# A change to a kernel

A Trainium2 kernel in Tile for eight cores. Each change is traced through the code before it is run; then its result is given, and at the end why.

## The inputs

From the reference program:

~~~python
kernel_name = 'mk_macaron_d1_jaxref_r8_d34b66'
~~~

The reference program's inputs, by name, type and shape, before any split over the cores:

~~~text
L0_attn_hidden_states: bfloat16 [1, 2048, 512]
L0_attn_Wq: bfloat16 [4096, 512]
L0_attn_Wk: bfloat16 [1024, 512]
L0_attn_Wv: bfloat16 [1024, 512]
L0_attn_Wo: bfloat16 [512, 4096]
L0_attn_Wg: bfloat16 [4096, 512]
L0_attn_Win: bfloat16 [32, 512]
L0_attn_dt_bias: bfloat16 [32]
L0_attn_A_log_bias: bfloat16 [32]
L0_attn_gnorm_w: bfloat16 [128]
L0_ffn_router_weight: bfloat16 [64, 512]
L0_ffn_router_bias: bfloat16 [64]
L0_ffn_expert_bias: bfloat16 [64, 512]
~~~

## The kernel

This version passes the check below.

~~~python
import numpy as np
import ml_dtypes
import concourse.bass as bass
import concourse.tile as tile
from concourse import mybir
BF = mybir.dt.bfloat16
F32 = mybir.dt.float32
ACT = mybir.ActivationFunctionType
ALU = mybir.AluOpType
PSUM = bass.MemoryType.PSUM
DRAM = bass.MemoryType.DRAM
GROUPS = [list(range(8))]
CORES = ("core_a", "core_b", "hbm")
P = 128
HID = 512
L = 2048
NCH = 16
NH = 4
def input_shard_spec():
    return {
        "L0_attn_Wq": (CORES, None),
        "L0_attn_Wk": (CORES, None),
        "L0_attn_Wv": (CORES, None),
        "L0_attn_Wg": (CORES, None),
        "L0_attn_Win": (CORES, None),
        "L0_attn_dt_bias": (CORES,),
        "L0_attn_A_log_bias": (CORES,),
        "L0_attn_Wo": (None, CORES),
    }
def _tables():
    inv = 1.0 / 10000.0 ** (np.arange(0, P, 2, dtype=np.float32) / P)
    ang = np.arange(L, dtype=np.float32)[None, :] * inv.astype(np.float32)[:, None]
    cos = np.concatenate([np.cos(ang), np.cos(ang)], 0)
    sin = np.concatenate([-np.sin(ang), np.sin(ang)], 0)
    idx = np.arange(P)
    b16 = lambda a: np.ascontiguousarray(a.astype(ml_dtypes.bfloat16))
    sel = np.zeros((P, 8, P), np.float32)
    for n in range(8):
        for s in range(8):
            for t in range(16):
                sel[s * 16 + t, n, n * 16 + t] = 1.0
    return dict(
        cs=b16(np.stack([cos, sin], 1)),
        ident=b16(np.eye(P)),
        ident32=np.eye(P, dtype=np.float32),
        ones=b16(np.full((P, P), 1.0 / P)),
        sel=b16(sel),
        tri=(idx[:, None] <= idx[None, :]).astype(np.float32),
        one32=np.ones((P, P), np.float32),
        mask=np.where(idx[None, :] >= idx[:, None], 0.0, -1e30).astype(np.float32),
    )
def kernel(tc: tile.TileContext, ins: dict, outs: list) -> None:
    from contextlib import ExitStack
    nc = tc.nc
    out = outs[0]
    x_d = ins["L0_attn_hidden_states"]
    with ExitStack() as es:
        const = es.enter_context(tc.tile_pool(name="const", bufs=1))
        big = es.enter_context(tc.tile_pool(name="big", bufs=1))
        work = es.enter_context(tc.tile_pool(name="work", bufs=2))
        small = es.enter_context(tc.tile_pool(name="small", bufs=4))
        psum = es.enter_context(tc.tile_pool(name="psum", bufs=1, space=PSUM))
        dram = es.enter_context(tc.tile_pool(name="dram", bufs=1, space=DRAM))
        def pst(tag, bufs, shape=(P, 512), dt=F32):
            return psum.tile(list(shape), dt, name="ps_" + tag, tag=tag, bufs=bufs)
        pid = nc.sync.partition_id()
        xv = x_d.rearrange("o (a n r t) h -> (o r) a n t h", a=2, n=8, r=8, t=16)
        xb = []
        for a in range(2):
            t = big.tile([P, HID], BF, name=f"xb{a}")
            nc.sync.dma_start(
                out=t[:],
                in_=xv[bass.ds(pid, 1), a].rearrange("o n t h -> (o n) t h"),
            )
            xb.append(t)
        tab = _tables()
        def load_const(name, dt):
            arr = tab[name]
            d = nc.inline_tensor(arr, name=f"c_{name}")
            t = const.tile(list(arr.shape), dt, name=name)
            nc.scalar.dma_start(out=t[:], in_=d[:])
            return t
        ident = load_const("ident", BF)
        rw = const.tile([64, HID], BF, name="rw")
        nc.sync.dma_start(out=rw[:], in_=ins["L0_ffn_router_weight"][:, :])
        eb = const.tile([64, HID], BF, name="eb")
        nc.sync.dma_start(out=eb[:], in_=ins["L0_ffn_expert_bias"][:, :])
        rb = const.tile([1, 64], BF, name="rb")
        nc.sync.dma_start(out=rb[:], in_=ins["L0_ffn_router_bias"][:].unsqueeze(0))
        onesrow = const.tile([1, P], BF, name="onesrow")
        nc.vector.memset(onesrow[:], 1.0)
        eps = const.tile([P, 1], F32, name="eps")
        nc.vector.memset(eps[:], 1e-5)
        def load_w(key, rows):
            nt = rows // P
            tag = {"Wq": "ktok", "Wg": "vtok"}.get(key, "raw_" + key)
            t = big.tile([P, nt, HID], BF, name="raw_" + key, tag=tag)
            nc.sync.dma_start(
                out=t[:], in_=ins["L0_attn_" + key].rearrange("(a p) h -> p a h", p=P)
            )
            return t
        win = const.tile([NH, HID], BF, name="raw_Win")
        nc.sync.dma_start(out=win[:], in_=ins["L0_attn_Win"][:, :])
        wv = load_w("Wv", 128)
        wk = load_w("Wk", 128)
        wg = load_w("Wg", 512)
        wq = load_w("Wq", 512)
        wo = load_w("Wo", 512)
        dtb = const.tile([P, NH], BF, name="dtb")
        nc.sync.dma_start(out=dtb[:], in_=ins["L0_attn_dt_bias"][:].partition_broadcast(P))
        alog = const.tile([P, NH], BF, name="alog")
        nc.sync.dma_start(
            out=alog[:], in_=ins["L0_attn_A_log_bias"][:].partition_broadcast(P)
        )
        gw = const.tile([P, 1], BF, name="gw")
        nc.sync.dma_start(out=gw[:], in_=ins["L0_attn_gnorm_w"][:].unsqueeze(1))
        tri = load_const("tri", F32)
        one32 = load_const("one32", F32)
        ident32 = load_const("ident32", F32)
        mask = load_const("mask", F32)
        ones = load_const("ones", BF)
        cs_t = load_const("cs", BF)
        sel = load_const("sel", BF)
        rwT = const.tile([P, 4, 64], BF, name="rwT")
        pt = pst("proj", 2, (P, 4, 64), BF)
        for kt in range(4):
            nc.tensor.transpose(pt[:, kt, :], rw[:, kt * P : (kt + 1) * P], ident[:64, :64])
        nc.vector.tensor_copy(rwT[:], pt[:])
        def ln_stats(src, nm):
            st = small.tile([P, 6], F32, name="st", tag="st")
            nc.vector.bn_stats(st[:], src)
            mv = small.tile([P, 2], F32, name="mv", tag="mv")
            nc.vector.bn_aggr(mv[:], st[:])
            rs = small.tile([P, 1], F32, name="rs", tag="rs")
            nc.scalar.activation(rs[:], mv[:, 1:2], ACT.Ln, bias=eps[:])
            nc.scalar.activation(rs[:], rs[:], ACT.Exp, scale=-0.5)
            return mv, rs
        def normed_T(src, mv, rs, dst):
            h = work.tile([P, HID], BF, name="h", tag="h")
            nc.vector.tensor_scalar(
                h[:], src, mv[:, 0:1], rs[:], op0=ALU.subtract, op1=ALU.mult
            )
            p = pst("proj", 2, (P, 4, P), BF)
            for kt in range(4):
                nc.tensor.transpose(p[:, kt, :], h[:, kt * P : (kt + 1) * P], ident[:])
            nc.vector.tensor_copy(dst, p[:])
        def ffn(src, dst):
            mv, rs = ln_stats(src, "f")
            hT = work.tile([P, 4, P], BF, name="hT", tag="hT")
            normed_T(src, mv, rs, hT[:])
            pl = pst("proj", 2, (P, 64))
            for kt in range(4):
                nc.tensor.matmul(pl[:], hT[:, kt, :], rwT[:, kt, :], start=kt == 0, stop=False)
            nc.tensor.matmul(pl[:], onesrow[:], rb[:], start=False, stop=True)
            m8 = small.tile([P, 8], F32, name="m8", tag="m8")
            nc.vector.max(m8[:], pl[:])
            nm = small.tile([P, 1], F32, name="nm", tag="nm")
            nc.vector.tensor_scalar(nm[:], m8[:, 0:1], -1.0, None, op0=ALU.mult)
            ex = small.tile([P, 64], F32, name="ex", tag="ex")
            z = small.tile([P, 1], F32, name="z", tag="z")
            nc.scalar.activation(ex[:], pl[:], ACT.Exp, bias=nm[:], accum_out=z[:])
            w = small.tile([P, 64], BF, name="w", tag="w")
            ws = small.tile([P, 1], F32, name="ws", tag="ws")
            nc.vector.scalar_tensor_tensor(
                w[:], pl[:], m8[:, 7:8], ex[:], op0=ALU.is_ge, op1=ALU.mult, accum_out=ws[:]
            )
            pw = pst("proj", 2, (64, P), BF)
            nc.tensor.transpose(pw[:], w[:], ident[:])
            wT = small.tile([64, P], BF, name="wT", tag="wT")
            nc.scalar.copy(wT[:], pw[:])
            pm = pst("proj", 2)
            nc.tensor.matmul(pm[:], wT[:], eb[:], start=True, stop=True)
            s2 = small.tile([P, 1], F32, name="s2", tag="s2")
            nc.vector.tensor_scalar(z[:], z[:], 2.0, None, op0=ALU.mult)
            nc.vector.reciprocal(s2[:], z[:])
            u = small.tile([P, 1], F32, name="u", tag="u")
            nc.vector.scalar_tensor_tensor(
                u[:], ws[:], s2[:], rs[:], op0=ALU.mult, op1=ALU.mult
            )
            c = small.tile([P, 1], F32, name="c", tag="c")
            nc.vector.tensor_scalar(c[:], mv[:, 0:1], u[:], -1.0, op0=ALU.mult, op1=ALU.mult)
            nc.vector.tensor_scalar(u[:], u[:], 1.0, None, op0=ALU.add)
            t = work.tile([P, HID], F32, name="t", tag="fft", bufs=1)
            nc.vector.tensor_scalar(t[:], src, u[:], c[:], op0=ALU.mult, op1=ALU.add)
            nc.vector.scalar_tensor_tensor(
                dst, pm[:], s2[:], t[:], op0=ALU.mult, op1=ALU.add
            )
        def exchange(dst, src, pattern, repeat):
            with tc.collective(replica_groups=GROUPS, shared_outs=[dst], sems=1) as cc:
                (recv,) = cc.sems
                kw = dict(repeat=pattern) if repeat else dict(rearrange=pattern)
                inc = cc.remote_dma_broadcast_einops(dst, src, remote_sem=recv, **kw)
                cc.wait_inc(recv, inc, acquire=[dst])
        x1 = []
        every = []
        for a in range(2):
            t = big.tile([P, HID], F32, name=f"x1_{a}")
            ffn(xb[a][:], t[:])
            x1.append(t)
            mv, rs = ln_stats(t[:], "n")
            hn = work.tile([P, 4, P], BF, name="hn", tag="hn")
            normed_T(t[:], mv, rs, hn[:])
            ev = big.tile([P, 8, 4, P], BF, name=f"ev{a}", tag=f"ev{a}")
            exchange(ev[:], hn[:], "R p k f -> S p R k f", True)
            hc = big.tile([P, 4, 8, P], BF, name=f"hc{a}")
            for kt in range(4):
                nc.vector.tensor_copy(
                    hc[:, kt].rearrange("p n (r t) -> p n r t", r=8),
                    ev[:, :, kt, :].rearrange("p r (n t) -> p n r t", n=8),
                )
            every.append(hc)
        def wT4(dst, srcs, scale=None):
            p = pst("proj", 2, (P, 4, P), BF)
            for i, s in enumerate(srcs):
                nc.tensor.transpose(p[:, i, :], s, ident[:])
            if scale is None:
                nc.scalar.copy(dst, p[:])
            else:
                nc.vector.tensor_scalar(dst, p[:], scale, None, op0=ALU.mult)
        sl = lambda i: slice(i * P, (i + 1) * P)
        wvT = const.tile([P, 4, 132], BF, name="wvT")
        wT4(wvT[:, :, 0:P], [wv[:, 0, sl(k)] for k in range(4)])
        pw_ = pst("proj", 2, (P, 4, NH), BF)
        for kt in range(4):
            nc.tensor.transpose(pw_[:, kt, :], win[:, sl(kt)], ident[:NH, :NH])
        nc.vector.tensor_copy(wvT[:, :, P : P + NH], pw_[:])
        wkT = const.tile([P, 4, P], BF, name="wkT")
        wT4(wkT[:], [wk[:, 0, sl(k)] for k in range(4)])
        wgT = const.tile([P, NH, 4, P], BF, name="wgT")
        wqT = const.tile([P, NH, 4, P], BF, name="wqT")
        woT = const.tile([P, NH, HID], BF, name="woT")
        for h in range(NH):
            wT4(wgT[:, h], [wg[:, h, sl(k)] for k in range(4)])
        for h in range(NH):
            wT4(wqT[:, h], [wq[:, h, sl(k)] for k in range(4)])
        gw32 = const.tile([P, 1], F32, name="gw32")
        nc.vector.tensor_copy(gw32[:], gw[:])
        for h in range(NH):
            wT4(
                woT[:, h, :].rearrange("p (a b) -> p a b", a=4),
                [wo[:, k, sl(h)] for k in range(4)],
                gw32[:],
            )
        nA = const.tile([P, NH], F32, name="nA")
        nc.scalar.activation(nA[:], alog[:], ACT.Exp)
        nc.vector.tensor_scalar(nA[:], nA[:], -1.0, None, op0=ALU.mult)
        gate, qT, qe, vw, dec = {}, {}, {}, {}, {}
        ktok = big.tile([P, NCH, P], BF, name="ktok", tag="ktok")
        vtok = big.tile([P, NCH, P], BF, name="vtok", tag="vtok")
        bcol = big.tile([P, NCH, NH], F32, name="bcol")
        cdec = big.tile([P, NCH, NH], F32, name="cdec")
        wcol = big.tile([P, NCH, NH], F32, name="wcol")
        def grp(g, kt):
            n0 = (g % 2) * 4
            return every[g // 2][:, kt, n0 : n0 + 4, :]
        def v_dt(half):
            ev = every[half]
            zt = small.tile([P, 8, NH], F32, name="zt", tag="zt", bufs=2)
            for n2 in range(4):
                p = pst("proj", 2, (P, 2, 256))
                for j in range(2):
                    n = n2 * 2 + j
                    for kt in range(4):
                        nc.tensor.matmul(
                            p[:, j, 0:132],
                            ev[:, kt, n, :],
                            wvT[:, kt, :],
                            start=kt == 0,
                            stop=kt == 3,
                        )
                c0 = half * 8 + n2 * 2
                nc.scalar.copy(vtok[:, c0 : c0 + 2, :], p[:, :, 0:P])
                nc.vector.tensor_tensor(
                    zt[:, n2 * 2 : n2 * 2 + 2, :],
                    p[:, :, P : P + NH],
                    dtb[:].unsqueeze(1).broadcast_to([P, 2, NH]),
                    op=ALU.add,
                )
            s32 = lambda nm: small.tile([P, 8, NH], F32, name=nm, tag=nm, bufs=2)
            na = s32("na")
            nc.vector.scalar_tensor_tensor(
                na[:], zt[:], -1.0, zt[:], op0=ALU.mult, op1=ALU.min
            )
            nc.scalar.activation(na[:], na[:], ACT.Exp)
            nc.scalar.activation(na[:], na[:], ACT.Ln, bias=1.0)
            dt = s32("dt")
            nc.vector.scalar_tensor_tensor(
                dt[:], zt[:], 0.0, na[:], op0=ALU.max, op1=ALU.add
            )
            g = s32("g")
            nc.vector.tensor_tensor(
                g[:], dt[:], nA[:].unsqueeze(1).broadcast_to([P, 8, NH]), op=ALU.mult
            )
            pg = pst("proj", 2, (P, 2, 32))
            gf = g[:].rearrange("p a b -> p (a b)")
            nc.tensor.matmul(pg[:, 0, :], tri[:], gf, start=True, stop=True)
            nc.tensor.matmul(pg[:, 1, :], one32[:], gf, start=True, stop=True)
            G = s32("G")
            Gf = G[:].rearrange("p a b -> p (a b)")
            nc.vector.tensor_copy(Gf, pg[:, 0, :])
            hs = slice(half * 8, half * 8 + 8)
            nc.scalar.activation(
                cdec[:, hs, :].rearrange("p a b -> p (a b)"), pg[:, 1, :], ACT.Exp
            )
            nc.vector.tensor_scalar(dt[:], dt[:], 1e-18, None, op0=ALU.max)
            nc.scalar.activation(dt[:], dt[:], ACT.Ln)
            nc.vector.tensor_tensor(bcol[:, hs, :], dt[:], G[:], op=ALU.subtract)
            wl = s32("wl")
            nc.vector.tensor_tensor(
                wl[:].rearrange("p a b -> p (a b)"),
                pg[:, 1, :],
                bcol[:, hs, :].rearrange("p a b -> p (a b)"),
                op=ALU.add,
            )
            nc.scalar.activation(wcol[:, hs, :], wl[:], ACT.Exp)
            pr = pst("proj", 2, (32, P))
            nc.tensor.transpose(pr[:], Gf, ident32[:])
            grow = small.tile([32, P], F32, name="grow", tag="grow", bufs=2)
            nc.vector.tensor_copy(grow[:], pr[:])
            erow = small.tile([32, P], BF, name="erow", tag="erow", bufs=2)
            nc.scalar.activation(erow[:], pr[:], ACT.Exp)
            gd = dram.tile([32, P], F32, name=f"gd{half}")
            ed = dram.tile([32, P], BF, name=f"ed{half}")
            nc.sync.dma_start(out=gd[:], in_=grow[:])
            nc.sync.dma_start(out=ed[:], in_=erow[:])
            return gd, ed
        def bcast(c, gd, ed):
            rs = slice((c % 8) * 4, (c % 8) * 4 + 8)
            Gb = work.tile([P, 8 * P], F32, name="Gb", tag="Gb")
            eGb = work.tile([P, 8 * P], BF, name="eGb", tag="eGb")
            nc.sync.dma_start(
                out=Gb[:], in_=gd[rs, :].rearrange("a b -> (a b)").partition_broadcast(P)
            )
            nc.sync.dma_start(
                out=eGb[:], in_=ed[rs, :].rearrange("a b -> (a b)").partition_broadcast(P)
            )
            v = lambda t: t[:].rearrange("p (n h i) -> p n h i", n=2, h=NH)
            return v(Gb), v(eGb)
        def gates(g):
            gate[g] = big.tile([P, NH, 512], BF, name="gate", tag="gate", bufs=3)
            for h in range(NH):
                p = pst("proj", 2)
                for kt in range(4):
                    nc.tensor.matmul(
                        p[:], wgT[:, h, kt, :], grp(g, kt), start=kt == 0, stop=kt == 3
                    )
                nc.scalar.activation(
                    gate[g][:, h, :], p[:], ACT.Silu
                )
        def qk(g):
            raw = work.tile([P, NH + 1, 512], BF, name="raw", tag="raw")
            sw = work.tile([P, NH + 1, 512], BF, name="sw", tag="sw", bufs=1)
            for h in (4, 0, 1, 2, 3):
                p = pst("proj", 2)
                for kt in range(4):
                    w = wkT[:, kt, :] if h == 4 else wqT[:, h, kt, :]
                    nc.tensor.matmul(p[:], w, grp(g, kt), start=kt == 0, stop=kt == 3)
                nc.scalar.copy(raw[:, h, :], p[:])
            nc.sync.dma_start(out=sw[0:64], in_=raw[64:128])
            nc.sync.dma_start(out=sw[64:128], in_=raw[0:64])
            gs = slice(g * 512, (g + 1) * 512)
            bc = lambda i: cs_t[:, i, gs].unsqueeze(1).broadcast_to([P, NH + 1, 512])
            nc.vector.tensor_tensor(raw[:], raw[:], bc(0), op=ALU.mult)
            nc.vector.tensor_tensor(sw[:], sw[:], bc(1), op=ALU.mult)
            qT[g] = big.tile([P, NH + 1, 512], BF, name="qT", tag="qT", bufs=3)
            nc.vector.tensor_tensor(qT[g][:], raw[:], sw[:], op=ALU.add)
            p = pst("proj", 2, (P, 4, P), BF)
            for j in range(4):
                nc.tensor.transpose(
                    p[:, j, :], qT[g][:, NH, sl(j)], ident[:]
                )
            nc.scalar.copy(ktok[:, g * 4 : g * 4 + 4, :], p[:])
        def decays(c, Gb, eGb):
            n = c % 2
            gm = work.tile([P, NH, P], F32, name="gm", tag="gm")
            nc.gpsimd.tensor_tensor(
                gm[:], Gb[:, n], mask[:].unsqueeze(1).broadcast_to([P, NH, P]), op=ALU.add
            )
            dec[c] = big.tile([P, NH, P], BF, name="dec", tag="dec", bufs=6)
            vw[c] = big.tile([P, NH, P], BF, name="vw", tag="vw", bufs=4)
            qe[c] = big.tile([P, NH, P], BF, name="qe", tag="qe", bufs=4)
            for h in range(NH):
                nc.scalar.activation(
                    dec[c][:, h, :], gm[:, h, :], ACT.Exp, bias=bcol[:, c, h : h + 1]
                )
            nc.gpsimd.tensor_tensor(
                vw[c][:],
                vtok[:, c, :].unsqueeze(1).broadcast_to([P, NH, P]),
                wcol[:, c, :].unsqueeze(2).broadcast_to([P, NH, P]),
                op=ALU.mult,
            )
            nc.vector.tensor_tensor(
                qe[c][:],
                qT[c // 4][:, 0:NH, sl(c % 4)],
                eGb[:, n],
                op=ALU.mult,
            )
        S32 = big.tile([P, NH, P], F32, name="S32")
        recv = [big.tile([P, 8, HID], BF, name=f"recv{a}") for a in range(2)]
        state = {}
        def chunk(c):
            cs = sl(c % 4)
            qt = qT[c // 4]
            ps = pst("s", 1, (P, NH, P))
            nc.tensor.matmul(ps[:], qt[:, NH, cs], qt[:, 0:NH, cs], start=True, stop=True)
            sd = work.tile([P, NH, P], BF, name="sd", tag="sd")
            nc.vector.tensor_tensor(sd[:], ps[:], dec[c][:], op=ALU.mult)
            py = pst("y", 2, (P, NH, P))
            nc.tensor.matmul(py[:], vtok[:, c, :], sd[:], start=True, stop=c == 0)
            if c > 0:
                sb = state["S"]
                for h in range(NH):
                    nc.tensor.matmul(
                        py[:, h, :], sb[:, h, :], qe[c][:, h, :], start=False, stop=h == NH - 1
                    )
            if c < NCH - 1:
                pc = pst("c", 1, (P, NH, P))
                nc.tensor.matmul(pc[:], ktok[:, c, :], vw[c][:], start=True, stop=True)
                if c == 0:
                    nc.vector.tensor_copy(S32[:], pc[:])
                else:
                    for h in range(NH):
                        nc.vector.scalar_tensor_tensor(
                            S32[:, h, :],
                            S32[:, h, :],
                            cdec[:, c, h : h + 1],
                            pc[:, h, :],
                            op0=ALU.mult,
                            op1=ALU.add,
                        )
                sb = work.tile([P, NH, P], BF, name="sb", tag="sb")
                nc.scalar.copy(sb[:], S32[:])
                state["S"] = sb
            sq = work.tile([P, NH, P], BF, name="sq", tag="sq")
            nc.scalar.activation(sq[:], py[:], ACT.Square)
            pss = pst("ss", 1, (P, NH, P))
            nc.tensor.matmul(pss[:], ones[:], sq[:], start=True, stop=True)
            lt = work.tile([P, NH, P], F32, name="lt", tag="lt", bufs=1)
            nc.scalar.activation(lt[:], pss[:], ACT.Ln, bias=eps[:])
            rr = work.tile([P, NH, P], BF, name="rr", tag="rr")
            nc.scalar.activation(rr[:], lt[:], ACT.Exp, scale=-0.5)
            yg = work.tile([P, NH, P], BF, name="yg", tag="yg")
            nc.vector.tensor_tensor(yg[:], py[:], gate[c // 4][:, :, cs], op=ALU.mult)
            nc.vector.tensor_tensor(yg[:], yg[:], rr[:], op=ALU.mult)
            po = pst("o", 1)
            for h in range(NH):
                nc.tensor.matmul(
                    po[:], yg[:, h, :], woT[:, h, :], start=h == 0, stop=h == NH - 1
                )
            if c % 2 == 0:
                state["o"] = work.tile([P, 2, HID], BF, name="ob", tag="ob")
            ob = state["o"]
            nc.scalar.copy(ob[:, c % 2, :], po[:])
            if c % 2 == 1:
                n = c % 8
                exchange(
                    recv[c // 8][:, n - 1 : n + 1, :], ob[:], "R (S t) c f -> S (R t) c f", False
                )
        fin = [big.tile([P, 8, HID], BF, name=f"fin{a}", tag=f"ev{a}") for a in range(2)]
        ov = out.rearrange("o (a n r t) h -> (o a) n t r h", a=2, n=8, r=8, t=16)
        def finish(a):
            pa = pst("proj", 2)
            for n in range(8):
                nc.tensor.matmul(pa[:], sel[:, n, :], recv[a][:, n, :], start=n == 0, stop=n == 7)
            x2 = work.tile([P, HID], F32, name="x2", tag="x2", bufs=1)
            nc.vector.tensor_tensor(x2[:], pa[:], x1[a][:], op=ALU.add)
            ob = work.tile([P, HID], BF, name="fo", tag="fo", bufs=1)
            ffn(x2[:], ob[:])
            exchange(fin[a][:], ob[:], "R p f -> S p R f", True)
            for n in range(8):
                nc.sync.dma_start(out=ov[a, n], in_=fin[a][n * 16 : (n + 1) * 16])
        gb = [None, None]
        for half in range(2):
            gb[half] = v_dt(half)
            gates(half * 2)
            gates(half * 2 + 1)
            qk(half * 2)
            qk(half * 2 + 1)
            for c in range(half * 8, half * 8 + 8):
                if c % 2 == 0:
                    bb = bcast(c, *gb[half])
                decays(c, *bb)
                chunk(c)
        finish(0)
        finish(1)
~~~

## The check

Each version is built for the chip and then run in the instruction-level simulator with its race detector on. The run must end, and the outputs must be finite and agree with the reference within bounds. A version can fail by a data race, a semaphore race, a deadlock, NaN or inf, wrong values, a read of memory that it has not written, or a refusal by the build. The simulator fills memory that was never written with NaN and refuses most reads of bytes that still belong to an earlier tile. Tile gives a tile its slot at its first write; tiles of one tag take their slots in the order in which the code first writes them, while other ready work may be reordered; a deadlock over slots is found when the kernel is built. The race detector takes semaphore waits and drains, with what follows from them, as order. Queue order serves between TensorE's matmuls and transposes, except in the row-tile case below; on another engine it does not order a compute instruction's write after an earlier compute instruction's read, whatever the distance. It also counts as data races, when nothing orders them, two engines on one PSUM bank and 32-partition quadrant, reads included; two matmuls from different row tiles of one tiling mode into one bank and quadrant; and two Pool instructions in which different Q7 cores both read or both write the same 16 partitions, the cores being counted from each operand's start partition. A wait on an engine's compute instruction covers its earlier compute instructions. Most reads of SBUF or PSUM bytes last written under another tensor's name are refused, padding included.

## Change 1, to the kernel above

~~~diff
--- before.py
+++ after.py
@@ -63,6 +63,7 @@
         dram = es.enter_context(tc.tile_pool(name="dram", bufs=1, space=DRAM))
         def pst(tag, bufs, shape=(P, 512), dt=F32):
             return psum.tile(list(shape), dt, name="ps_" + tag, tag=tag, bufs=bufs)
+        nc.scalar.preload_act_table_set("natural_log_exp_and_others")
         pid = nc.sync.partition_id()
         xv = x_d.rearrange("o (a n r t) h -> (o r) a n t h", a=2, n=8, r=8, t=16)
         xb = []
@@ -78,7 +79,7 @@
             arr = tab[name]
             d = nc.inline_tensor(arr, name=f"c_{name}")
             t = const.tile(list(arr.shape), dt, name=name)
-            nc.scalar.dma_start(out=t[:], in_=d[:])
+            nc.gpsimd.dma_start(out=t[:], in_=d[:])
             return t
         ident = load_const("ident", BF)
         rw = const.tile([64, HID], BF, name="rw")
@@ -93,8 +94,8 @@
         nc.vector.memset(eps[:], 1e-5)
         def load_w(key, rows):
             nt = rows // P
-            tag = {"Wq": "ktok", "Wg": "vtok"}.get(key, "raw_" + key)
-            t = big.tile([P, nt, HID], BF, name="raw_" + key, tag=tag)
+            tag = {"Wq": "ktok", "Wg": "vtok", "Wo": "gate"}.get(key, "raw_" + key)
+            t = big.tile([P, nt, HID], BF, name="raw_" + key, tag=tag, bufs=4 if tag == "gate" else 1)
             nc.sync.dma_start(
                 out=t[:], in_=ins["L0_attn_" + key].rearrange("(a p) h -> p a h", p=P)
             )
@@ -145,7 +146,11 @@
                 nc.tensor.transpose(p[:, kt, :], h[:, kt * P : (kt + 1) * P], ident[:])
             nc.vector.tensor_copy(dst, p[:])
         def ffn(src, dst):
+            for _ in ffn_steps(src, dst):
+                pass
+        def ffn_steps(src, dst):
             mv, rs = ln_stats(src, "f")
+            yield
             hT = work.tile([P, 4, P], BF, name="hT", tag="hT")
             normed_T(src, mv, rs, hT[:])
             pl = pst("proj", 2, (P, 64))
@@ -159,6 +164,7 @@
             ex = small.tile([P, 64], F32, name="ex", tag="ex")
             z = small.tile([P, 1], F32, name="z", tag="z")
             nc.scalar.activation(ex[:], pl[:], ACT.Exp, bias=nm[:], accum_out=z[:])
+            yield
             w = small.tile([P, 64], BF, name="w", tag="w")
             ws = small.tile([P, 1], F32, name="ws", tag="ws")
             nc.vector.scalar_tensor_tensor(
@@ -167,7 +173,7 @@
             pw = pst("proj", 2, (64, P), BF)
             nc.tensor.transpose(pw[:], w[:], ident[:])
             wT = small.tile([64, P], BF, name="wT", tag="wT")
-            nc.scalar.copy(wT[:], pw[:])
+            nc.vector.tensor_copy(wT[:], pw[:])
             pm = pst("proj", 2)
             nc.tensor.matmul(pm[:], wT[:], eb[:], start=True, stop=True)
             s2 = small.tile([P, 1], F32, name="s2", tag="s2")
@@ -185,14 +191,17 @@
             nc.vector.scalar_tensor_tensor(
                 dst, pm[:], s2[:], t[:], op0=ALU.mult, op1=ALU.add
             )
-        def exchange(dst, src, pattern, repeat):
-            with tc.collective(replica_groups=GROUPS, shared_outs=[dst], sems=1) as cc:
-                (recv,) = cc.sems
-                kw = dict(repeat=pattern) if repeat else dict(rearrange=pattern)
-                inc = cc.remote_dma_broadcast_einops(dst, src, remote_sem=recv, **kw)
-                cc.wait_inc(recv, inc, acquire=[dst])
+        def exchange(cc, k, dst, src, pattern, repeat):
+            kw = dict(repeat=pattern) if repeat else dict(rearrange=pattern)
+            inc = cc.remote_dma_broadcast_einops(dst, src, remote_sem=cc.sems[k], **kw)
+            cc.wait_inc(cc.sems[k], inc, acquire=[dst])
         x1 = []
         every = []
+        evs = [big.tile([P, 8, 4, P], BF, name=f"ev{a}", tag=f"ev{a}") for a in range(2)]
+        cc1 = es.enter_context(ExitStack())
+        ccg = cc1.enter_context(
+            tc.collective(replica_groups=GROUPS, shared_outs=[e[:] for e in evs], sems=2)
+        )
         for a in range(2):
             t = big.tile([P, HID], F32, name=f"x1_{a}")
             ffn(xb[a][:], t[:])
@@ -200,8 +209,8 @@
             mv, rs = ln_stats(t[:], "n")
             hn = work.tile([P, 4, P], BF, name="hn", tag="hn")
             normed_T(t[:], mv, rs, hn[:])
-            ev = big.tile([P, 8, 4, P], BF, name=f"ev{a}", tag=f"ev{a}")
-            exchange(ev[:], hn[:], "R p k f -> S p R k f", True)
+            ev = evs[a]
+            exchange(ccg, a, ev[:], hn[:], "R p k f -> S p R k f", True)
             hc = big.tile([P, 4, 8, P], BF, name=f"hc{a}")
             for kt in range(4):
                 nc.vector.tensor_copy(
@@ -209,6 +218,16 @@
                     ev[:, :, kt, :].rearrange("p r (n t) -> p n r t", n=8),
                 )
             every.append(hc)
+        cc1.close()
+        recv = [big.tile([P, 8, HID], BF, name=f"recv{a}") for a in range(2)]
+        fin = [big.tile([P, 8, HID], BF, name=f"fin{a}", tag=f"ev{a}") for a in range(2)]
+        cc = es.enter_context(
+            tc.collective(
+                replica_groups=GROUPS,
+                shared_outs=[t[:] for t in recv + fin],
+                sems=10,
+            )
+        )
         def wT4(dst, srcs, scale=None):
             p = pst("proj", 2, (P, 4, P), BF)
             for i, s in enumerate(srcs):
@@ -276,6 +295,7 @@
                     dtb[:].unsqueeze(1).broadcast_to([P, 2, NH]),
                     op=ALU.add,
                 )
+            yield
             s32 = lambda nm: small.tile([P, 8, NH], F32, name=nm, tag=nm, bufs=2)
             na = s32("na")
             nc.vector.scalar_tensor_tensor(
@@ -323,7 +343,7 @@
             ed = dram.tile([32, P], BF, name=f"ed{half}")
             nc.sync.dma_start(out=gd[:], in_=grow[:])
             nc.sync.dma_start(out=ed[:], in_=erow[:])
-            return gd, ed
+            gb[half] = (gd, ed)
         def bcast(c, gd, ed):
             rs = slice((c % 8) * 4, (c % 8) * 4 + 8)
             Gb = work.tile([P, 8 * P], F32, name="Gb", tag="Gb")
@@ -337,7 +357,7 @@
             v = lambda t: t[:].rearrange("p (n h i) -> p n h i", n=2, h=NH)
             return v(Gb), v(eGb)
         def gates(g):
-            gate[g] = big.tile([P, NH, 512], BF, name="gate", tag="gate", bufs=3)
+            gate[g] = big.tile([P, NH, 512], BF, name="gate", tag="gate", bufs=4)
             for h in range(NH):
                 p = pst("proj", 2)
                 for kt in range(4):
@@ -347,29 +367,33 @@
                 nc.scalar.activation(
                     gate[g][:, h, :], p[:], ACT.Silu
                 )
-        def qk(g):
-            raw = work.tile([P, NH + 1, 512], BF, name="raw", tag="raw")
-            sw = work.tile([P, NH + 1, 512], BF, name="sw", tag="sw", bufs=1)
-            for h in (4, 0, 1, 2, 3):
-                p = pst("proj", 2)
-                for kt in range(4):
-                    w = wkT[:, kt, :] if h == 4 else wqT[:, h, kt, :]
-                    nc.tensor.matmul(p[:], w, grp(g, kt), start=kt == 0, stop=kt == 3)
-                nc.scalar.copy(raw[:, h, :], p[:])
-            nc.sync.dma_start(out=sw[0:64], in_=raw[64:128])
-            nc.sync.dma_start(out=sw[64:128], in_=raw[0:64])
+        def qk_steps(g):
+            qT[g] = big.tile([P, NH + 1, 512], BF, name="qT", tag="qT", bufs=3)
             gs = slice(g * 512, (g + 1) * 512)
-            bc = lambda i: cs_t[:, i, gs].unsqueeze(1).broadcast_to([P, NH + 1, 512])
-            nc.vector.tensor_tensor(raw[:], raw[:], bc(0), op=ALU.mult)
-            nc.vector.tensor_tensor(sw[:], sw[:], bc(1), op=ALU.mult)
-            qT[g] = big.tile([P, NH + 1, 512], BF, name="qT", tag="qT", bufs=3)
-            nc.vector.tensor_tensor(qT[g][:], raw[:], sw[:], op=ALU.add)
-            p = pst("proj", 2, (P, 4, P), BF)
-            for j in range(4):
-                nc.tensor.transpose(
-                    p[:, j, :], qT[g][:, NH, sl(j)], ident[:]
-                )
-            nc.scalar.copy(ktok[:, g * 4 : g * 4 + 4, :], p[:])
+            for hs in ((0, 4), (1, 2), (3,)):
+                nh = len(hs)
+                raw = work.tile([P, 2, 512], BF, name="raw", tag="raw", bufs=3)
+                sw = work.tile([P, 2, 512], BF, name="sw", tag="sw", bufs=3)
+                for j, h in enumerate(hs):
+                    p = pst("proj", 2)
+                    for kt in range(4):
+                        w = wkT[:, kt, :] if h == 4 else wqT[:, h, kt, :]
+                        nc.tensor.matmul(p[:], w, grp(g, kt), start=kt == 0, stop=kt == 3)
+                    nc.scalar.copy(raw[:, j, :], p[:])
+                nc.sync.dma_start(out=sw[0:64, 0:nh], in_=raw[64:128, 0:nh])
+                nc.sync.dma_start(out=sw[64:128, 0:nh], in_=raw[0:64, 0:nh])
+                bc = lambda i: cs_t[:, i, gs].unsqueeze(1).broadcast_to([P, nh, 512])
+                st = hs[1] - hs[0] if nh == 2 else 1
+                dst = qT[g][:, hs[0] : hs[-1] + 1 : st, :]
+                nc.vector.tensor_tensor(raw[:, 0:nh], raw[:, 0:nh], bc(0), op=ALU.mult)
+                nc.vector.tensor_tensor(sw[:, 0:nh], sw[:, 0:nh], bc(1), op=ALU.mult)
+                nc.vector.tensor_tensor(dst, raw[:, 0:nh], sw[:, 0:nh], op=ALU.add)
+                if 4 in hs:
+                    p = pst("proj", 2, (P, 4, P), BF)
+                    for j in range(4):
+                        nc.tensor.transpose(p[:, j, :], qT[g][:, NH, sl(j)], ident[:])
+                    nc.vector.tensor_copy(ktok[:, g * 4 : g * 4 + 4, :], p[:])
+                yield
         def decays(c, Gb, eGb):
             n = c % 2
             gm = work.tile([P, NH, P], F32, name="gm", tag="gm")
@@ -378,7 +402,6 @@
             )
             dec[c] = big.tile([P, NH, P], BF, name="dec", tag="dec", bufs=6)
             vw[c] = big.tile([P, NH, P], BF, name="vw", tag="vw", bufs=4)
-            qe[c] = big.tile([P, NH, P], BF, name="qe", tag="qe", bufs=4)
             for h in range(NH):
                 nc.scalar.activation(
                     dec[c][:, h, :], gm[:, h, :], ACT.Exp, bias=bcol[:, c, h : h + 1]
@@ -389,24 +412,29 @@
                 wcol[:, c, :].unsqueeze(2).broadcast_to([P, NH, P]),
                 op=ALU.mult,
             )
-            nc.vector.tensor_tensor(
-                qe[c][:],
-                qT[c // 4][:, 0:NH, sl(c % 4)],
-                eGb[:, n],
-                op=ALU.mult,
-            )
-        S32 = big.tile([P, NH, P], F32, name="S32")
-        recv = [big.tile([P, 8, HID], BF, name=f"recv{a}") for a in range(2)]
         state = {}
-        def chunk(c):
+        def scores(c):
             cs = sl(c % 4)
             qt = qT[c // 4]
             ps = pst("s", 1, (P, NH, P))
             nc.tensor.matmul(ps[:], qt[:, NH, cs], qt[:, 0:NH, cs], start=True, stop=True)
             sd = work.tile([P, NH, P], BF, name="sd", tag="sd")
             nc.vector.tensor_tensor(sd[:], ps[:], dec[c][:], op=ALU.mult)
+            state["sd", c] = sd
+            if c > 0:
+                qe[c] = big.tile([P, NH, P], BF, name="qe", tag="qe", bufs=4)
+                nc.vector.tensor_tensor(
+                    qe[c][:],
+                    qT[c // 4][:, 0:NH, sl(c % 4)],
+                    bb[c // 2][1][:, c % 2],
+                    op=ALU.mult,
+                )
+        def yout(c):
+            cs = sl(c % 4)
             py = pst("y", 2, (P, NH, P))
-            nc.tensor.matmul(py[:], vtok[:, c, :], sd[:], start=True, stop=c == 0)
+            nc.tensor.matmul(
+                py[:], vtok[:, c, :], state.pop(("sd", c))[:], start=True, stop=c == 0
+            )
             if c > 0:
                 sb = state["S"]
                 for h in range(NH):
@@ -416,32 +444,37 @@
             if c < NCH - 1:
                 pc = pst("c", 1, (P, NH, P))
                 nc.tensor.matmul(pc[:], ktok[:, c, :], vw[c][:], start=True, stop=True)
+                sb = work.tile([P, NH, P], BF, name="sb", tag="sb")
                 if c == 0:
-                    nc.vector.tensor_copy(S32[:], pc[:])
+                    nc.vector.tensor_copy(sb[:], pc[:])
                 else:
                     for h in range(NH):
                         nc.vector.scalar_tensor_tensor(
-                            S32[:, h, :],
-                            S32[:, h, :],
+                            sb[:, h, :],
+                            state["S"][:, h, :],
                             cdec[:, c, h : h + 1],
                             pc[:, h, :],
                             op0=ALU.mult,
                             op1=ALU.add,
                         )
-                sb = work.tile([P, NH, P], BF, name="sb", tag="sb")
-                nc.scalar.copy(sb[:], S32[:])
                 state["S"] = sb
             sq = work.tile([P, NH, P], BF, name="sq", tag="sq")
             nc.scalar.activation(sq[:], py[:], ACT.Square)
+            yg = work.tile([P, NH, P], BF, name="yg", tag="yg")
+            nc.vector.tensor_tensor(yg[:], py[:], gate[c // 4][:, :, cs], op=ALU.mult)
             pss = pst("ss", 1, (P, NH, P))
             nc.tensor.matmul(pss[:], ones[:], sq[:], start=True, stop=True)
+            state["y", c] = (yg, pss)
+        def norm(c):
+            yg, pss = state.pop(("y", c))
             lt = work.tile([P, NH, P], F32, name="lt", tag="lt", bufs=1)
             nc.scalar.activation(lt[:], pss[:], ACT.Ln, bias=eps[:])
             rr = work.tile([P, NH, P], BF, name="rr", tag="rr")
             nc.scalar.activation(rr[:], lt[:], ACT.Exp, scale=-0.5)
-            yg = work.tile([P, NH, P], BF, name="yg", tag="yg")
-            nc.vector.tensor_tensor(yg[:], py[:], gate[c // 4][:, :, cs], op=ALU.mult)
             nc.vector.tensor_tensor(yg[:], yg[:], rr[:], op=ALU.mult)
+            state["yn", c] = yg
+        def proj_out(c):
+            yg = state.pop(("yn", c))
             po = pst("o", 1)
             for h in range(NH):
                 nc.tensor.matmul(
@@ -454,32 +487,71 @@
             if c % 2 == 1:
                 n = c % 8
                 exchange(
-                    recv[c // 8][:, n - 1 : n + 1, :], ob[:], "R (S t) c f -> S (R t) c f", False
-                )
-        fin = [big.tile([P, 8, HID], BF, name=f"fin{a}", tag=f"ev{a}") for a in range(2)]
+                    cc,
+                    c // 2,
+                    recv[c // 8][:, n - 1 : n + 1, :],
+                    ob[:],
+                    "R (S t) c f -> S (R t) c f",
+                    False,
+                )
         ov = out.rearrange("o (a n r t) h -> (o a) n t r h", a=2, n=8, r=8, t=16)
-        def finish(a):
+        def finish_steps(a):
             pa = pst("proj", 2)
             for n in range(8):
                 nc.tensor.matmul(pa[:], sel[:, n, :], recv[a][:, n, :], start=n == 0, stop=n == 7)
             x2 = work.tile([P, HID], F32, name="x2", tag="x2", bufs=1)
             nc.vector.tensor_tensor(x2[:], pa[:], x1[a][:], op=ALU.add)
+            yield
             ob = work.tile([P, HID], BF, name="fo", tag="fo", bufs=1)
-            ffn(x2[:], ob[:])
-            exchange(fin[a][:], ob[:], "R p f -> S p R f", True)
+            yield from ffn_steps(x2[:], ob[:])
+            exchange(cc, 8 + a, fin[a][:], ob[:], "R p f -> S p R f", True)
             for n in range(8):
                 nc.sync.dma_start(out=ov[a, n], in_=fin[a][n * 16 : (n + 1) * 16])
+            yield
         gb = [None, None]
-        for half in range(2):
-            gb[half] = v_dt(half)
-            gates(half * 2)
-            gates(half * 2 + 1)
-            qk(half * 2)
-            qk(half * 2 + 1)
-            for c in range(half * 8, half * 8 + 8):
-                if c % 2 == 0:
-                    bb = bcast(c, *gb[half])
-                decays(c, *bb)
-                chunk(c)
-        finish(0)
-        finish(1)
+        bb = {}
+        def dec_step(c):
+            if c >= NCH:
+                return
+            if c % 2 == 0:
+                bb[c // 2] = bcast(c, *gb[c // 8])
+            decays(c, *bb[c // 2])
+        with tc.manual_schedule(engines={mybir.EngineType.Activation}):
+            va = v_dt(0)
+            next(va)
+            list(va)
+            gates(0)
+            gates(1)
+            list(qk_steps(0))
+            vb = v_dt(1)
+            next(vb)
+            gates(2)
+            gates(3)
+            nc.scalar.preload_act_table_set("natural_log_exp_and_others")
+            dec_step(0)
+            dec_step(1)
+            list(vb)
+            fillers = []
+            fa = None
+            scores(0)
+            for c in range(NCH):
+                if c % 4 == 0 and c < 12:
+                    fillers = qk_steps(c // 4 + 1)
+                yout(c)
+                dec_step(c + 2)
+                if c + 1 < NCH:
+                    if c % 4 == 3:
+                        list(fillers)
+                    else:
+                        next(fillers, None)
+                    scores(c + 1)
+                norm(c)
+                if c > 0:
+                    proj_out(c - 1)
+                if c == 10:
+                    fa = finish_steps(0)
+                if c >= 10:
+                    next(fa, None)
+            list(fa)
+            proj_out(NCH - 1)
+        list(finish_steps(1))
~~~

### Trace

1. Hunks in order.
   - A table preload is added at the top. Constant loads move from the ACT queue to the Pool queue.
   - Raw Wo joins tag "gate" with `bufs=4`; gate goes from 3 to 4 slots.
   - `ffn` becomes generator `ffn_steps` with two yields. The `wT` copy moves to DVE.
   - `exchange` takes an open collective and a semaphore index. `ccg` has 2 semaphores over ev0/ev1; `cc` has 10 over recv and fin.
   - `v_dt` gains a yield and sets `gb[half]` itself.
   - `qk` is split into three head groups, with `raw`/`sw` [P,2,512] at 3 slots each. The ktok copy moves to DVE.
   - `qe` moves into `scores`. `chunk` is split into `scores`, `yout`, `norm` and `proj_out`. S32 is dropped; the state is the bf16 `sb`.
   - `finish` becomes a generator. The main loop is pipelined, with ACT under `manual_schedule`.

2. Pool DMA loads. Each inline array has its tile's dtype, so there is no cast, and SWDGE permits plain copies. The destinations are SBUF. The longest row is `cs`, 2*2048*2 = 8192 B, contiguous per partition. Legal.

3. Tag "gate". Raw Wo is [128,4,512] bf16 = 4096 B, the same as a gate tile. First writes run Wo, gate0, gate1, gate2, gate3: five tiles on four slots. gate3 takes Wo's slot once the `woT` transposes have read it. Those stand before the main loop and depend on nothing in it. No cycle.

4. Space. "gate" grows 4096 B and the separate raw Wo loses 4096 B. raw+sw go from 2*5120+5120 = 15360 B to 6*2048 = 12288 B. S32 returns 2048 B. Total use falls.

5. PSUM is proj 2, s 1, y 2, c 1, ss 1, o 1 = 8 banks, unchanged. Could a generator hold a proj tile over a yield while other work needs both slots? `pl` is held from the third `next(fa)` to the fourth. `next(fa)` runs first at c=10 (pa, x2), then c=11 (statistics), c=12 (pl, Exp), c=13 (the rest). The qk fillers end at c=11 through `list(fillers)`, so no other proj tile is requested between. `v_dt` yields after its last p is copied out, and `pa` is read before its yield.

6. `qk_steps`. Group (0,4) gives `st=4`, slice 0:5:4, so heads 0 and 4; raw j=0 is head 0 and j=1 is head 4. Group (1,2) gives 1:3:1 and (3,) gives 3:4:1. Shapes are [P,2,512] or [P,1,512] on every side. In the last group only `0:nh` of raw and sw is written, and only that is read. ktok transposes head 4 after the first group's add. Every head is written before `scores` of that group is issued, as the next step counts.

7. Fillers by hand. c=0 creates `qk_steps(1)`; `next` at 0, 1 and 2 runs its three groups; c=3 exhausts it, then `scores(4)`. c=4 and c=8 do the same for groups 2 and 3. From c=12 the exhausted generator returns None. c=15 skips the branch. qT has 3 slots; qT[3] is first written at c=8, and qT[0] was last read by `scores(3)` at c=2. `qT[g]` is thus always complete before `scores`, and ktok before `yout`.

8. Decay lookahead. `dec_step(0)` and `(1)` run before the loop, after `list(va)` set gb[0]. Iteration c issues c+2, so `yout(c)` finds vw[c] and `scores(c+1)` finds dec[c+1]. `dec_step(8)` at c=6 uses gb[1], set by `list(vb)` before the loop; `dec_step(16)` returns. eGb has 2 slots: pair 2 is fetched at c=2, and pair 0's last read is `scores(1)` at c=0. Pair 1, read by `scores(3)` at c=2, stays in the other slot. dec (6), vw (4) and qe (4) exceed the lookahead.

9. State. At c=0 `sb` is copied from pc. At c=1 each head reads `state["S"]` (slot 0) and writes the new sb (slot 1). At c=2 the new sb needs slot 0; its readers, the c=1 matmuls into py and the c=1 update, come earlier. One PSUM input and one SBUF tensor per instruction, all starting at partition 0. Does bf16 state spoil values? The old code already rounded S32 to bf16 for the matmul; now up to 15 roundings of about 2^-9 accumulate, damped by `cdec`, then normalised and added to a residual. Likely inside bounds; the bounds are not printed. The DVE computes in FP32 internally, and this is an elementwise update, not a reduction.

10. yg, pss, po. yg(c) is written in `yout(c)`, scaled in `norm(c)`, read in `proj_out(c)` at iteration c+1. Two slots: yg(c+2) needs yg(c), whose `proj_out` stands one iteration before. pss has one slot; `norm(c)` reads it before `yout(c+1)` writes. lt has one slot, consumed inside `norm`. sd has two: sd(c+1) is written after `yout(c)` was issued.

11. ACT fixed in code order: can an earlier ACT instruction wait on a later one? At iteration c the order is Square(c), four Exp for c+2, raw copies, Ln and Exp of `norm(c)`, then the ob copy of c-1. Each input comes from instructions written earlier. The statistics in fa at c=11 need recv[0], whose last send (k=3) is issued by `proj_out(7)` at c=8 on every core. No cycle.

12. Semaphores. Pairs use k = c//2 = 0..7 and finals 8 and 9, ten in all; ccg uses 0 and 1. Within each collective each semaphore carries one exchange, so no increment of another exchange of that collective can meet its wait. Each recv slice is written once: n-1:n+1 covers 0:2, 2:4, 4:6, 6:8 per half.

13. fin and ev share a slot. Could a peer write fin0 while this core reads ev0? All ev reads (the hc copies) precede the opening of `cc`, which names fin in `shared_outs`; `cc1.close()` stands between. What opening does inside is not printed. `ob` has two slots over eight sends; its release after sending is recorded by the broadcast call, whose body is not printed either. The Trainium skill does not say how these calls signal.

14. Moved names. `gb` and `bb` are assigned before the first call that uses them. `fa` begins at c=10 and its `next` has a default. The DVE copies of pw and the ktok PSUM tile read bf16 PSUM, which the Trainium skill allows for VectorE at any element-aligned address; their outputs lie in SBUF.

15. Weighing. No certain fault was found. The riskiest new access is the remote write into fin over ev's slot; the preceding hc copies and `shared_outs` at the opening of `cc` close it. Next come the bf16 state and the fixed ACT order. The forecast is that it passes.

Verdict before the run: it passes the check (chance of passing: 72 in 100).

### Result

The version passed the check.

## Why change 1 passed

A near version read memory that it had not written, or went out of bounds:

~~~text
concourse.bass_interp.WorkerFailure: Worker process crashed during simulation: 1 (exit code 1), 2 (exit code 1), 3 (exit code 1), 4 (exit code 1), 5 (exit code 1), 6 (exit code 1), 7 (exit code 1), 8 (exit code 1)
Worker 1 raised RuntimeError: Attempt to read data for sbuf tensor qT_799 (id: 142) accessed memory that's partially uninitialized
(The other workers' errors are in this exception's `raised`, and on stderr.)
~~~

From that version to this one:

~~~diff
--- before.py
+++ after.py
@@ -403,5 +403,4 @@
             dec[c] = big.tile([P, NH, P], BF, name="dec", tag="dec", bufs=6)
             vw[c] = big.tile([P, NH, P], BF, name="vw", tag="vw", bufs=4)
-            qe[c] = big.tile([P, NH, P], BF, name="qe", tag="qe", bufs=4)
             for h in range(NH):
                 nc.scalar.activation(
@@ -412,10 +411,4 @@
                 vtok[:, c, :].unsqueeze(1).broadcast_to([P, NH, P]),
                 wcol[:, c, :].unsqueeze(2).broadcast_to([P, NH, P]),
-                op=ALU.mult,
-            )
-            nc.vector.tensor_tensor(
-                qe[c][:],
-                qT[c // 4][:, 0:NH, sl(c % 4)],
-                eGb[:, n],
                 op=ALU.mult,
             )
@@ -429,4 +422,12 @@
             nc.vector.tensor_tensor(sd[:], ps[:], dec[c][:], op=ALU.mult)
             state["sd", c] = sd
+            if c > 0:
+                qe[c] = big.tile([P, NH, P], BF, name="qe", tag="qe", bufs=4)
+                nc.vector.tensor_tensor(
+                    qe[c][:],
+                    qT[c // 4][:, 0:NH, sl(c % 4)],
+                    bb[c // 2][1][:, c % 2],
+                    op=ALU.mult,
+                )
         def yout(c):
             cs = sl(c % 4)
~~~

The place most easily broken is the `qe` product, which reads `qT[c // 4][:, 0:NH, sl(c % 4)]`, all four heads, while `qk_steps` now writes qT in three groups spread over iterations.

In the near version that product stood in `decays`, run two chunks ahead. At c=2 the loop calls `dec_step(c + 2)`, hence `decays(4)`, before `next(fillers, None)` issues the last group `(3,)` of `qk_steps(1)`. Groups `(0, 4)` and `(1, 2)` came at c=0 and c=1, so heads 0, 4, 1 and 2 stood in `qT[1]` and head 3 did not. That fits "accessed memory that's partially uninitialized" on `qT_799`; the message names neither chunk nor instruction, so chunk 4 is the likely reader. The deciding rule, that unwritten memory may as a rule not be read, is the stated check and the message; the order comes from the code.

Here the product stands in `scores`. `scores(4)` runs at c=3, after `list(fillers)`, with `qT[1]` complete. `qT[2]` and `qT[3]` follow likewise at c=7 and c=11. In the kernel before the change, both `qk` calls of a half ran whole before that half's chunk loop.

On a chip. No chip run of this version is shown, and a pass in the simulator leaves that open.

The trace in hindsight. Step 7 decided it: all three groups issue by c=2 and "`list(fillers)`" precedes `scores(4)`. Step 1 noted that `qe` moves into `scores`, but no later step joined that read to the fillers, and step 15 ranked the fin write as riskiest instead. One word of step 15 is false: the fin write over ev's slot is not new, since the kernel before the change already gave fin the tag `ev{a}`; only the collective that carries it changed. 

Step 13 rested on the unprinted bodies of the collective calls, and step 9 on unprinted bounds. The simulator pass settles step 9's bf16 state for these inputs and the fixed ACT order of step 11; for the fin slot it shows only that this run met no race.

To carry over. When a producer is split into steps interleaved with a loop, list for each lookahead read which steps have been issued by that trip, and compare with the heads the read's slice covers.
